# A change to a kernel

A Trainium2 kernel in raw Bass. Each change is traced through the code before it is run; then its result is given, and at the end why.

## The inputs

From the reference program:

~~~python
kernel_name = 'mk_flamingo_gated_d1_seqx_r8_4a3878'
~~~

The reference program's inputs, by name, type and shape:

~~~text
x: float32 [16, 128, 128]
ctx_1024: float32 [16, 128, 128]
g_xattn: float32 [1]
g_ffn: float32 [1]
L0_xattn_Wq: float32 [128, 128]
L0_xattn_bq: float32 [128]
L0_xattn_Wk: float32 [128, 128]
L0_xattn_bk: float32 [128]
L0_xattn_Wv: float32 [128, 128]
L0_xattn_bv: float32 [128]
L0_xattn_Wo: float32 [128, 128]
L0_xattn_bo: float32 [128]
L0_ffn_gate_w: float32 [128, 8]
L0_ffn_gate_b: float32 [8]
L0_ffn_w1: float32 [8, 128, 512]
L0_ffn_b1: float32 [8, 512]
L0_ffn_w2: float32 [8, 512, 128]
L0_ffn_b2: float32 [8, 128]
~~~

## The kernel

This version passes the check below. Parts that the changes do not touch are left out, as marked.

~~~python
import numpy as np
import concourse.bass as bass
from concourse import mybir
from contextlib import ExitStack
SEQS, QLEN, D = 16, 128, 128
HEADS, HD = 16, 8
EXPERTS, HID = 8, 512
TOKENS = SEQS * QLEN
P = 128
CHUNK = 4
CT = CHUNK * QLEN
CHUNKS = SEQS // CHUNK
# ... lines 13 to 15 left out
HALVES = 2
# ... lines 17 to 22 left out
CAP = TOKENS + P
TILES = TOKENS // P + EXPERTS - 1
# ... lines 25 to 30 left out
GROUP = CHUNK
GROUPS = SEQS // GROUP
EARLY = -(-((SEQS - GROUP) * QLEN - EXPERTS * (P - 1)) // P)
LATE = TILES - EARLY
FIRST_PACK = (("wk", D), ("bk", 1), ("wq", D), ("bq", 1), ("ident", P), ("bv", 1))
VALUE_PACK = (("wv", D),)
LATE_PACK = (("wo", D), ("wog", EXPERTS), ("gate_w", EXPERTS), ("centre", P), ("wo_rows", D), ("bo_col", 1),
             ("expert_no", EXPERTS), ("region", EXPERTS), ("upto", EXPERTS * EXPERTS), ("tiles_no", TILES),
# ... lines 39 to 42 left out
def build(nc, io):
    fp32, bf16 = mybir.dt.float32, mybir.dt.bfloat16
    i32, u32 = mybir.dt.int32, mybir.dt.uint32
    ALU, ACT, AX = mybir.AluOpType, mybir.ActivationFunctionType, mybir.AxisListType
    ds = bass.ds
    rows_dram = nc.dram_tensor("rows_dram", [EXPERTS * CAP + P, RW], fp32, kind="Internal").ap()
    with ExitStack() as ctx:
# ... lines 50 to 65 left out
        (_, wog, gate_w, centre, wo_rows, bo_col, expert_no, region, upto, tiles_no, token_no, row_no, spare) = (
            field("late", LATE_PACK, n) for n, _ in LATE_PACK)
        upto = upto.rearrange("p (e f) -> p e f", e=EXPERTS)
        identb, before = (field("half", HALF_PACK, n) for n, _ in HALF_PACK)
# ... lines 70 to 77 left out
        routed = sb("routed", [P, SEQS, RW])
        ctxT = sb("ctxT", [P, TOKENS])
# ... lines 80 to 95 left out
        probs = [sb(f"probs{u}", [P, HALVES, 2, CHUNK, P]) for u in range(2)]
        oT = [sb(f"oT{u}", [P, HALVES, P]) for u in range(2)]
# ... lines 98 to 101 left out
        logit, top, shifted, escore, hit = (sb(n, E3) for n in ("logit", "top", "shifted", "escore", "hit"))
        found = sb("found", E3, u32)
        best2 = sb("best2", [P, SEQS, 2])
        chosenb = [sb(f"chosenb{g}", [P, GROUP + 1, EXPERTS], bf16) for g in range(GROUPS)]
# ... lines 106 to 108 left out
        count_i = sb("count_i", [P, EXPERTS], i32)
        full, ends, adjust, left, behind = (sb(n, [P, EXPERTS]) for n in ("full", "ends", "adjust", "left", "behind"))
        done = sb("done", [P, EXPERTS + 1])
        tab8 = sb("tab8", [P, EXPERTS, EXPERTS])
        past = sb("past", [P, LATE, EXPERTS])
        tile_e, tile_r, tile_at, tile_end = (sb(n, [P, LATE]) for n in ("tile_e", "tile_r", "tile_at", "tile_end"))
        bases, limit, limit_step = sb("bases", [P, GROUPS, EXPERTS]), sb("limit", [P, EXPERTS + 1]), sb("limit_step", [P, EXPERTS])
# ... lines 116 to 118 left out
        tab = sb("tab", [1, 2 * TILES], i32)
        R, LOADS = 6, 12
        assert EARLY < R
# ... lines 122 to 134 left out
        pairs = [ctx.enter_context(nc.psum_tensor(f"pair{i}", [P, 2 * CT], fp32)) for i in range(3)]
        act_bank, dve_bank = (ctx.enter_context(nc.psum_tensor(f"bank{i}", [P, CT], fp32)) for i in (6, 7))
        bank = [pair[:, k * CT:(k + 1) * CT] for pair in pairs for k in range(2)]
        bank += [act_bank[:, :], dve_bank[:, :]]
        pv_out = act_bank[:, 0:HALVES * P].rearrange("p (t q) -> p t q", t=HALVES)
        heads_turned = act_bank[:, 256:384]
        max_turned = act_bank[0:4 * PAIRS, 384:384 + P // 2].bitcast(bf16)
        pv_turned = dve_bank[:, 0:HALVES * P]
        projected = dve_bank[:, 256:256 + XW]
        gate_x = dve_bank[:, 392:392 + CHUNK * EXPERTS]
        ranks = dve_bank[:, 424:424 + (GROUP + 1) * EXPERTS].rearrange("p (t e) -> p t e", e=EXPERTS)
# ... lines 146 to 166 left out
        s_s2, s_exp, s_pv, s_ot, s_ott = (sem(n) for n in (
# ... lines 168 to 171 left out
        s_shift, s_gexp, s_oh, s_rank, s_routed = (sem(n) for n in (
            "gate_logits_shifted", "gate_exp_ready", "choice_ready", "ranks_ready", "row_places_ready"))
        s_scat, s_scat_last = sem("first_rows_scattered"), sem("last_rows_scattered")
        s_base = sem("next_group_bases_ready")
# ... lines 176 to 179 left out
        s_out = sem("results_stored")
# ... lines 181 to 184 left out
        class Order:
            def __init__(self, eng, s):
                self.eng, self.sem, self.n, self.at = eng, s, 0, {}
            def after(self, ins):
                self.mark(ins, None)
                self.eng.wait_ge(self.sem, self.n)
            def mark(self, ins, what):
                self.n += 1
                ins.then_inc(self.sem, 1)
                self.at[what] = self.n
            def need(self, what):
                self.eng.wait_ge(self.sem, self.at[what])
# ... lines 197 to 212 left out
        def pair_uses():
            for n in range(SEQS):
                q, _, s, _, _ = items(n)
                for t in range(HALVES):
                    if s is not None:
                        yield "shifted", s, t
# ... lines 219 to 222 left out
                if n in FRONT_Q:
                    yield "q", FRONT_Q[n], 0
        uses = list(pair_uses())
        home = {use: k % 3 for k, use in enumerate(uses)}
        ahead = {use: uses[k - 3] if k >= 3 else ("start", k, 0) for k, use in enumerate(uses)}
        for k, s in enumerate(range(SEQS - LAG_S2, SEQS)):
            for t, last in enumerate((("score", SEQS - 1, 0), ("shifted", SEQS - LAG_S2 - 1, 1))):
                home["shifted", s, t] = home[last]
                ahead["shifted", s, t] = ("shifted", s - 1, t) if k else last
        spare_pair = home["score", SEQS - 1, 1]
# ... lines 233 to 238 stand in the diff
                return bank[{"k": (0, 3), "q": (2, 5)}[n][c]]
            return bank[2 * home[n, c, 0]]
        def turned_bank(c):
            return bank[(1, 4)[c]] if c < 2 else bank[2 * home["k", c, 0] + 1]
        def value_bank(c):
            return bank[6] if c < 2 else bank[2 * home["q", c, 0] + 1]
        def group(g):
            return slice(g * GROUP, (g + 1) * GROUP)
        def out_place(t):
            if t < EARLY - 1:
                return bank[6][:, t * D:(t + 1) * D]
            return bank[5 + (t - EARLY + 1) % 2][:, 0:D]
        block = ctx.enter_context(nc.Block())
        @block.sync
        def _(sp):
# ... lines 254 to 257 left out
            def slots(c):
                zeros = io["zeros"].to_broadcast([2 * HD, PAIRS * CT])
# ... lines 260 to 288 left out
            def padding():
                sp.dma_start(b2g[:, :, :].rearrange("p e d -> p (e d)"), io["b2"].to_broadcast([P, EXPERTS * D])).then_inc(s_b2, 16)
                sp.wait_ge(s_late, 16)
                fronts = rows_dram[0:EXPERTS * CAP, :].rearrange("(e r) w -> r e w", r=CAP)[0:P]
                sp.dma_start(fronts, spare.unsqueeze(1).to_broadcast([P, EXPERTS, RW])).then_inc(s_spare, 16)
                sp.dma_start(rows_dram[EXPERTS * CAP:EXPERTS * CAP + P, :], spare).then_inc(s_spare, 16)
# ... lines 295 to 306 left out
            def load_tile(t):
                first = sp.value_load(tab[0:1, TILES + t:TILES + t + 1], min_val=0, max_val=EXPERTS * CAP)
# ... lines 309 to 311 left out
            sp.wait_ge(s_scat, 16 * (SEQS - GROUP))
            for t in range(EARLY):
# ... lines 314 to 316 left out
            sp.wait_ge(s_scat_last, 16 * GROUP)
            for t in range(EARLY, TILES):
                load_tile(t)
            sp.wait_ge(s_out, 16 * TILES)
        @block.gpsimd
        def _(pool):
            order = Order(pool, s_pool)
            G = nc.gpsimd
            order.after(G.memset(power[:, :], -0.5))
# ... lines 326 to 329 left out
            def powers(c):
# ... lines 331 to 333 left out
                order.after(G.tensor_tensor(shift[:, chunk(c)], mv[:, chunk(c), 0], rstd[:, chunk(c)], ALU.mult))
                order.after(G.tensor_scalar(shift[:, chunk(c)], shift[:, chunk(c)], -1.0, 0.0, ALU.mult, ALU.add))
                G.tensor_tensor(std[:, chunk(c)], veps[:, chunk(c)], rstd[:, chunk(c)], ALU.mult).then_inc(s_shift1, 1)
            def normalise(c):
                wait(pool, s_xt, c - RING + 1)
                for b in range(CHUNK):
                    at = c * CHUNK + b
                    ins = G.tensor_scalar(xn[c % RING][:, b, :], x[:, at, 0:D], rstd[:, at:at + 1], shift[:, at:at + 1],
                                          ALU.mult, ALU.add)
                ins.then_inc(s_xn["pool"], 1)
            def lower_parts(n, c):
# ... lines 345 to 347 left out
                order.after(G.tensor_copy(part[n][c % RING][:, 1, :], rest[n][c % RING][:, :]))
                G.tensor_tensor(part[n][c % RING][:, 2, :], rest[n][c % RING][:, :], part[n][c % RING][:, 1, :], ALU.subtract)\
                 .then_inc(s_low[n], 1)
            def add_bias(c):
                if c == 0:
                    pool.wait_ge(s_gates, 1)
                    pool.wait_ge(s_wog, 1)
                    order.after(G.tensor_tensor(box, box, gates[:, 0:1].to_broadcast([P, XW]), ALU.mult))
                pool.wait_ge(s_xg, c + 1)
                G.tensor_tensor(x[:, chunk(c), :], x[:, chunk(c), :], box.unsqueeze(1).to_broadcast([P, CHUNK, XW]), ALU.add)\
# ... lines 358 to 361 left out
            def scatter(seqs):
                for t in seqs:
                    pool.wait_ge(s_routed, t // GROUP + 1)
                    pool.indirect_dma_start(rows_dram, bass.IndirectOffsetOnAxis(ap=rowpos[:, t:t + 1], axis=0),
                                            routed[:, t, :], None).then_inc(s_scat if t < SEQS - GROUP else s_scat_last, 16)
            def split_max(n):
                pool.wait_ge(s_mx, HALVES * (n + 1))
                wait(pool, s_mt, n - 1)
                order.after(G.tensor_copy(nmax[n % 2][:, :, 0, :], smax[n % 2][:, :, :]))
                G.tensor_tensor(nmax[n % 2][:, :, 1, :], smax[n % 2][:, :, :], nmax[n % 2][:, :, 0, :], ALU.subtract)\
                 .then_inc(s_nm, 1)
            def gate_b2():
                pool.wait_ge(s_b2, 16)
                G.tensor_scalar(b2g[:, :, :].rearrange("p e d -> p (e d)"), b2g[:, :, :].rearrange("p e d -> p (e d)"),
                                gates[:, 1:2], 0.0, ALU.mult, ALU.add).then_inc(s_b2g, 1)
# ... lines 377 to 406 left out
            split_max(12)
            gate_b2()
            powers2(1)
            split_max(13)
            scatter((0, 1))
            split_max(14)
            scatter((2,))
            split_max(15)
            scatter((3,))
            powers2(2)
# ... lines 417 to 422 stand in the diff
                pool.wait_ge(s_tile[t % LOADS], 16 * (t // LOADS + 1))
                G.tensor_tensor(token[:, t:t + 1], rows[t][:, TOKEN_AT:TOKEN_AT + 1].bitcast(i32), again[:, t:t + 1], ALU.add)\
                 .then_inc(s_token, 1)
            find_tokens(0)
            for t in range(TILES):
                if t + 1 < TILES:
                    find_tokens(t + 1)
# ... lines 430 to 436 stand in the diff
            act.dma_start(packs["first"][:, :], io["first"]).then_inc(s_first, 16)
            act.dma_start(ctxT[:, 0:CT], io["ctxT"][:, 0:CT]).then_inc(s_cin[0], 16)
            act.wait_ge(s_ones, 1)
            A(junk[:, :], onesb[:, 0:1], ACT.Exp)
            act.dma_start(packs["value"][:, :], io["value"]).then_inc(s_wv, 16)
            act.dma_start(packs["late"][:, :], io["late"]).then_inc(s_late, 16)
            act.dma_start(packs["row"][:, :], io["row"].to_broadcast([P, packs["row"].shape[1]])).then_inc(s_row, 16)
            act.dma_start(packs["half"][:, :], io["half"]).then_inc(s_half, 16)
            act.wait_ge(s_first, 16)
            def high(n, c):
# ... lines 447 to 483 left out
            A(act_bank[:, :].rearrange("p (k d) -> p k d", d=P), spare[:, 0:P].unsqueeze(1).to_broadcast([P, CHUNK, P]), ACT.Copy)\
                .then_inc(s_azero, 1)
            def exponent(s, t):
                if t == 0:
                    wait(act, s_pv, s - 1)
                act.wait_ge(s_s2, HALVES * s + t + 1)
                A(probs[s % 2][:, t].rearrange("p h g q -> p (h g q)"), pairs[home["shifted", s, t]][:, :], ACT.Exp,
                  scale=HD ** -0.5).then_inc(s_exp, 1)
            def gate_exp(g):
                act.wait_ge(s_shift, g + 1)
                A(escore[:, group(g), :], shifted[:, group(g), :], ACT.Exp).then_inc(s_gexp, 1)
# ... lines 495 to 505 left out
            for n in range(SEQS):
# ... lines 507 to 525 left out
                if n - 1 in ROUTE:
                    gate_exp(ROUTE[n - 1])
# ... lines 528 to 536 left out
            act.wait_ge(s_ht, 12)
            act.wait_ge(s_mt, 16)
            copy_max(15, late_max)
            copy_heads(11, late_heads)
            exponent(13, 1)
            act.wait_ge(s_pv, 13)
            copy_sums(12)
            exponent(14, 0)
            act.wait_ge(s_pv, 14)
            copy_sums(13)
            act.wait_ge(s_ht, 13)
# ... lines 548 to 559 stand in the diff
            copy_heads(14, late_heads)
            act.wait_ge(s_ht, 16)
            copy_heads(15, late_heads)
            def copy_w1(t):
                e = act.value_load(tab[0:1, t:t + 1], min_val=0, max_val=EXPERTS - 1)
                A(w1cur[t % R], wexp[:, ds(e, 1), HC * D:WROW].rearrange("p a w -> p (a w)"), ACT.Copy).then_inc(s_w1, 1)
            def scale_rows(t):
                act.wait_ge(s_tile[t % LOADS], 16 * (t // LOADS + 1))
                wait(act, s_tt, t - R + 1)
                A(scaled[t % R], rows[t][:, 0:D], ACT.Identity, bias=rows[t][:, SHIFT_AT:SHIFT_AT + 1],
                  scale=rows[t][:, SCALE_AT:SCALE_AT + 1]).then_inc(s_z, 1)
            def turn_rows(t):
                act.wait_ge(s_tt, t + 1)
                wait(act, s_up, t - R + 1)
                A(rowsT[t % R], bank[0][:, 0:P], ACT.Copy).then_inc(s_ttc, 1)
            def relu(t):
                act.wait_ge(s_up, t + 1)
                wait(act, s_down, t - R + 1)
                for c in range(HC if t < EARLY else HC - 1):
                    ins = A(hidT[t % R][:, c, :], bank[1 + t % 2][:, c * P:(c + 1) * P], ACT.Relu,
# ... lines 580 to 583 left out
            for t in range(EARLY):
                copy_w1(t)
                if t == 1:
                    gate_exp(GROUPS - 1)
            scale_rows(0)
            for t in range(TILES + 1):
                if t + 1 < TILES and t + 1 != EARLY:
                    scale_rows(t + 1)
# ... lines 592 to 595 left out
                if t + 1 == EARLY:
                    scale_rows(t + 1)
        @block.vector
        def _(dve):
# ... lines 600 to 603 left out
            for g in range(GROUPS):
                V.memset(chosenb[g][:, GROUP, :], 0.0)
            V.memset(done[:, EXPERTS:EXPERTS + 1], 0.0)
            V.memset(again[:, 0:EARLY], 0)
            V.memset(limit[:, EXPERTS:EXPERTS + 1], float(EXPERTS * CAP + P))
            V.memset(routed[:, :, SCALE_AT:RW], 0.0)
            def first_stats(c):
# ... lines 611 to 613 left out
                order.after(ins)
                for b in range(c * CHUNK, (c + 1) * CHUNK):
                    ins = V.bn_aggr(mv[:, b, :], stats[:, b, :])
                order.after(ins)
                V.tensor_scalar(veps[:, chunk(c)], mv[:, chunk(c), 1], EPS, None, ALU.add).then_inc(s_veps, 1)
            def take_rest(n, c):
                dve.wait_ge(s_high[n], c + 1)
                wait(dve, s_low[n], c - RING + 1)
                V.scalar_tensor_tensor(out=rest[n][c % RING][:, :], in0=front_bank(n, c), scalar=bk if n == "k" else bq,
                                       in1=part[n][c % RING][:, 0, :], op0=ALU.add, op1=ALU.subtract).then_inc(s_rest[n], 1)
            def low_part(n):
                dve.wait_ge(s_mid[n], 1)
                V.tensor_tensor(part[n][0][:, 2, :], rest[n][0][:, :], part[n][0][:, 1, :], ALU.subtract).then_inc(s_low[n], 1)
            def x_gate(c, where):
                V.tensor_tensor(x[:, chunk(c), D:XW], where.rearrange("p (t e) -> p t e", e=EXPERTS),
                                std[:, chunk(c)].unsqueeze(2).to_broadcast([P, CHUNK, EXPERTS]), ALU.mult).then_inc(s_xg, 1)
            first_stats(0)
            dve.wait_ge(s_rstd, 1)
            for b in range(CHUNK - 1):
                ins = V.tensor_scalar(xn[0][:, b, :], x[:, b, 0:D], mv[:, b, 0:1], rstd[:, b:b + 1], ALU.subtract, ALU.mult)
# ... lines 634 to 638 left out
            V.tensor_copy(gwc[:, :], bank[7][:, 0:EXPERTS]).then_inc(s_gwc, 1)
# ... lines 640 to 647 left out
            def first_gates():
                dve.wait_ge(s_gox, 1)
                V.tensor_copy(wog, bank[7][:, 8:16])
                dve.wait_ge(s_row, 16)
                V.tensor_copy(bog, bank[7][:, 16:24]).then_inc(s_wog, 1)
                dve.wait_ge(s_shift1, 2)
                x_gate(0, bank[7][:, 64:96])
                x_gate(1, bank[7][:, 96:128])
                dve.wait_ge(s_gates, 1)
            turned = pv_turned.rearrange("p (j w) -> p j w", w=32)[:, :, 0:VZ].rearrange("p j (r d) -> p j r d", r=2)
            def maxima(q, t):
                if t == 0:
                    wait(dve, s_nm, q - 1)
                dve.wait_ge(s_s1, HALVES * q + t + 1)
                V.reduce_max(smax[q % 2][:, :, CHUNK * t:CHUNK * (t + 1)],
                             pairs[home["score", q, t]][:, :].rearrange("p (h g k) -> p h g k", h=2, g=CHUNK), axis=AX.X)\
# ... lines 664 to 670 left out
            def second_veps(g):
                dve.wait_ge(s_ag2, GROUP * (g + 1))
                V.tensor_scalar(veps2[:, group(g)], mv2[:, group(g), 1], EPS, None, ALU.add).then_inc(s_veps2, 1)
            GE = [P, GROUP, EXPERTS]
            def wide(a):
                return a.unsqueeze(2).to_broadcast(GE)
            def all_rows(a):
                return a.unsqueeze(1).to_broadcast(GE)
            def scale_logits(g):
                dve.wait_ge(s_rstd2, g + 1)
                of = group(g)
                order.mark(V.tensor_tensor(logit[:, of, :], routed[:, of, D:XW], wide(rstd2[:, of]), ALU.mult), "logit")
            def bias_logits(g):
                of = group(g)
                order.need("logit")
                order.mark(V.tensor_tensor(logit[:, of, :], logit[:, of, :], all_rows(gate_b), ALU.add), "logit")
            def sort_logits(g):
                order.need("logit")
                for t in range(g * GROUP, (g + 1) * GROUP):
                    ins = V.max(top[:, t, :], logit[:, t, :])
                order.mark(ins, "top")
            def shift_logits(g):
                of = group(g)
                order.need("top")
                V.tensor_tensor(shifted[:, of, :], top[:, of, :], top[:, of, 0:1].to_broadcast(GE), ALU.subtract)\
                 .then_inc(s_shift, 1)
            def find_experts(g):
                order.need("top")
                for t in range(g * GROUP, (g + 1) * GROUP):
                    ins = V.max_index(found[:, t, :], top[:, t, :], logit[:, t, :])
                order.mark(ins, "found")
            def take_best(g):
                of = group(g)
                order.need("found")
                order.mark(V.tensor_copy(best2[:, of, :], found[:, of, 0:2]), "best")
            def how_far_apart(g):
                of = group(g)
                order.need("best")
                order.mark(V.tensor_tensor(apart[:, of], best2[:, of, 1], best2[:, of, 0], ALU.subtract), "apart")
            def take_lead(g):
                of = group(g)
                dve.wait_ge(s_gexp, g + 1)
                order.need("apart")
                order.mark(V.scalar_tensor_tensor(out=lead[:, of], in0=escore[:, of, 1], scalar=0.0, in1=apart[:, of],
                                                  op0=ALU.is_gt, op1=ALU.mult), "lead")
            def pick_later(g):
                of = group(g)
                order.need("lead")
                order.mark(V.scalar_tensor_tensor(out=pickno[:, of], in0=lead[:, of], scalar=0.0, in1=best2[:, of, 0],
                                                  op0=ALU.max, op1=ALU.add), "pick")
            def mark_choice(g):
                order.need("pick")
                V.tensor_tensor(chosenb[g][:, 0:GROUP, :], all_rows(expert_no), wide(pickno[:, group(g)]), ALU.is_equal)\
                 .then_inc(s_oh, 1)
            def sum_scores(g):
                of = group(g)
                V.reduce_sum(esum[:, of], escore[:, of, :], axis=AX.X)
                V.scalar_tensor_tensor(out=w_a[:, of], in0=lead[:, of], scalar=0.0, in1=escore[:, of, 1],
                                       op0=ALU.is_gt, op1=ALU.mult)
                order.mark(V.scalar_tensor_tensor(out=w_b[:, of], in0=lead[:, of], scalar=0.0, in1=escore[:, of, 0],
                                                  op0=ALU.is_le, op1=ALU.mult), "sums")
            def invert_sums(g):
                of = group(g)
                order.need("sums")
                V.reciprocal(erec[:, of], esum[:, of])
                order.mark(V.tensor_tensor(weight[:, of], w_a[:, of], w_b[:, of], ALU.add), "weight")
            def weigh_rows(g):
                of = group(g)
                order.need("weight")
                order.mark(V.tensor_tensor(weight[:, of], weight[:, of], erec[:, of], ALU.mult), "weight")
            def scale_rows(g):
                of = group(g)
                order.need("weight")
                order.mark(V.tensor_tensor(routed[:, of, SCALE_AT], weight[:, of], rstd2[:, of], ALU.mult), "scale")
            def shift_rows(g):
                of = group(g)
                order.need("scale")
                V.scalar_tensor_tensor(out=routed[:, of, SHIFT_AT], in0=mv2[:, of, 0], scalar=-1.0, in1=routed[:, of, SCALE_AT],
                                       op0=ALU.mult, op1=ALU.mult)
# ... lines 750 to 755 left out
                take_best(g)
                how_far_apart(g)
            def weigh(g):
                take_lead(g)
                pick_later(g)
                mark_choice(g)
                sum_scores(g)
                invert_sums(g)
                weigh_rows(g)
                scale_rows(g)
# ... lines 766 to 772 stand in the diff
            def keep_chosen(g):
                of = group(g)
                order.need("hit")
                order.mark(V.tensor_tensor(hit[:, of, :], hit[:, of, :], chosenb[g][:, 0:GROUP, :], ALU.mult), "hit")
            def sum_places(g):
                of = group(g)
                order.need("hit")
                order.mark(V.reduce_sum(place[:, of], hit[:, of, :], axis=AX.X), "place")
            def round_places(g):
                of = group(g)
                order.need("place")
                V.tensor_copy(rowpos[:, of], place[:, of]).then_inc(s_routed, 1)
            def to_places(g):
                add_bases(g)
                keep_chosen(g)
                sum_places(g)
                round_places(g)
            E88 = [P, EXPERTS, EXPERTS]
            def past_ends(tiles, of_each):
                shape = [P, tiles, EXPERTS]
                order.after(V.tensor_tensor(tab8[:, :, :], upto, of_each.unsqueeze(1).to_broadcast(E88), ALU.mult))
                order.after(V.reduce_sum(ends[:, :], tab8[:, :, :], axis=AX.X))
                order.after(V.tensor_tensor(past[:, 0:tiles, :], ends[:, :].unsqueeze(1).to_broadcast(shape),
                                            tiles_no[:, 0:tiles].unsqueeze(2).to_broadcast(shape), ALU.is_le))
                order.after(V.reduce_sum(tile_e[:, 0:tiles], past[:, 0:tiles, :], axis=AX.X))
                if tiles == LATE:
                    V.tensor_tensor(past_limit[:, :, :], past[:, :, :], limit_step[:, :].unsqueeze(1).to_broadcast(shape), ALU.mult)
# ... lines 800 to 815 stand in the diff
                order.after(V.tensor_scalar(behind[:, :], behind[:, :], float(EARLY), 0.0, ALU.add, ALU.max))
                order.after(V.tensor_tensor(done[:, 0:EXPERTS], behind[:, :], full[:, :], ALU.min))
                order.after(V.tensor_tensor(behind[:, :], done[:, 1:EXPERTS + 1], done[:, 0:EXPERTS], ALU.subtract))
                V.tensor_scalar(first_at[:, :], done[:, 0:1], float(P), float(P), ALU.mult, ALU.add)
            def late_table():
                dve.wait_ge(s_base, GROUPS)
                V.tensor_tensor(limit_step[:, :], limit[:, 1:EXPERTS + 1], limit[:, 0:EXPERTS], ALU.subtract)
                order.after(V.scalar_tensor_tensor(out=count_i[:, :], in0=limit[:, 0:EXPERTS], scalar=float(P - 1), in1=region,
                                                   op0=ALU.add, op1=ALU.subtract))
                order.after(V.tensor_scalar(count_i[:, :], count_i[:, :], 7, None, ALU.arith_shift_right))
                order.after(V.tensor_copy(left[:, :], count_i[:, :]))
                order.after(V.tensor_tensor(left[:, :], left[:, :], done[:, 0:EXPERTS], ALU.subtract))
                order.after(V.tensor_tensor(adjust[:, :], behind[:, :], left[:, :], ALU.subtract))
                order.after(V.tensor_scalar(adjust[:, :], adjust[:, :], float(P), float(CAP), ALU.mult, ALU.add))
                past_ends(LATE, left[:, :])
                order.after(V.tensor_scalar(tile_at[:, :], tiles_no[:, 0:LATE], float(P), first_at[:, 0:1], ALU.mult, ALU.add))
                order.after(V.tensor_tensor(tile_r[:, :], tile_at[:, :], tile_r[:, :], ALU.add))
                order.after(V.reduce_sum(tile_end[:, :], past_limit[:, :, :], axis=AX.X))
                order.after(V.tensor_scalar(tile_end[:, :], tile_end[:, :], limit[:, 0:1], -float(P), ALU.add, ALU.add))
                V.tensor_scalar(tab[:, EARLY:TILES], tile_e[0:1, :], float(EXPERTS - 1), None, ALU.min)
                V.tensor_tensor(tab[:, TILES + EARLY:2 * TILES], tile_r[0:1, :], tile_end[0:1, :], ALU.min).then_inc(s_tabb, 1)
                order.after(V.tensor_tensor(tile_at[:, :], tile_r[:, :], tile_end[:, :], ALU.subtract))
                V.tensor_scalar(again[:, EARLY:TILES], tile_at[:, :], row_no, float(TOKENS), ALU.is_gt, ALU.mult).then_inc(s_again, 1)
            def weighted_heads(v):
# ... lines 840 to 842 left out
                V.tensor_tensor(heads_out[:, :, :, :], turned[:, :, :, 0:HD],
                                rsum[:, :, :].unsqueeze(3).to_broadcast([P, PAIRS, 2, HD]), ALU.mult).then_inc(s_norm, 1)
            def add_x(h, projected=projected):
                dve.wait_ge(s_xb, h // CHUNK + 1)
                V.scalar_tensor_tensor(out=routed[:, h, 0:XW], in0=projected, scalar=gates[:, 0:1], in1=x[:, h, :],
                                       op0=ALU.mult, op1=ALU.add).then_inc(s_x1, 1)
            for n in range(SEQS):
# ... lines 850 to 862 left out
                if g3 is not None:
                    keep_chosen(g3)
                    scale_rows(g3)
# ... lines 866 to 869 left out
                if g3 is not None:
                    sum_places(g3)
                    shift_rows(g3)
# ... lines 873 to 879 left out
                if g2 is not None:
                    sum_scores(g2)
                if g3 is not None:
                    round_places(g3)
# ... lines 884 to 889 left out
                if g2 is not None:
                    invert_sums(g2)
# ... lines 892 to 903 left out
                if n in PLACE:
                    dve.wait_ge(s_rank, PLACE[n] + 1)
# ... lines 906 to 915 left out
                if g2 is not None:
                    add_bases(g2)
                    weigh_rows(g2)
# ... lines 919 to 922 left out
            weigh_rows(1)
            moments(10)
            gather_moments(10)
            dve.wait_ge(s_rank, 2)
            add_bases(1)
            scale_rows(1)
            dve.wait_ge(s_wo, 12)
            add_x(11, late_projected)
            keep_chosen(1)
            shift_rows(1)
            moments(11)
            sum_places(1)
            gather_moments(11)
            round_places(1)
# ... lines 937 to 942 left out
            dve.wait_ge(s_wo, 13)
            add_x(12, late_projected)
            bias_logits(2)
            moments(12)
            sort_logits(2)
            gather_moments(12)
            shift_logits(2)
            find_experts(2)
            take_best(2)
            how_far_apart(2)
# ... lines 953 to 987 stand in the diff
            dve.wait_ge(s_rank, GROUPS)
            to_places(GROUPS - 1)
            late_table()
            def expert_of(t):
                return dve.value_load(tab[0:1, t:t + 1], min_val=0, max_val=EXPERTS - 1)
            def copy_w1(t, e):
                wait(dve, s_up, t - R + 1)
                wait(dve, s_ra, t - R + 1)
                V.tensor_copy(w1cur[t % R], wexp[:, ds(e, 1), HC * D:WROW].rearrange("p a w -> p (a w)")).then_inc(s_w1, 1)
            def add_b2(t, e):
                dve.wait_ge(s_tile[t % LOADS], 16 * (t // LOADS + 1))
                V.tensor_tensor(result[t], rows[t][:, 0:D], b2g[:, ds(e, 1), :].rearrange("p a d -> p (a d)"), ALU.add)\
                 .then_inc(s_xb2, 1)
            def relu(t):
# ... lines 1002 to 1004 left out
                V.tensor_scalar(hidT[t % R][:, c, :], bank[3 + t % 2][:, 0:P], w1cur[t % R][:, HID + c:HID + c + 1], 0.0,
                                ALU.add, ALU.max).then_inc(s_rv, 1)
            def add_out(t):
                dve.wait_ge(s_down, max(t + 1, EARLY - 1))
                dve.wait_ge(s_xb2, t + 1)
                V.scalar_tensor_tensor(out=result[t], in0=out_place(t), scalar=gates[:, 1:2], in1=result[t],
                                       op0=ALU.mult, op1=ALU.add).then_inc(s_res, 1)
            dve.wait_ge(s_tabb, 1)
            dve.wait_ge(s_b2g, 1)
            dve.wait_ge(s_w1, EARLY)
            AHEAD = 2
            for t in range(EARLY, EARLY + AHEAD):
                copy_w1(t, expert_of(t))
            for t in range(EARLY + AHEAD):
                add_b2(t, expert_of(t))
            for t in range(EARLY):
                add_out(t)
            for t in range(EARLY + AHEAD, TILES + 3):
                if EARLY <= t - 2 < TILES:
                    relu(t - 2)
                if EARLY <= t - 3 < TILES:
# ... lines 1026 to 1031 left out
        def _(pe):
# ... lines 1033 to 1052 left out
            def keep_warm(times, where=bank[5]):
                for k in range(times):
                    M(where, onesb[:, :], onesb[:, 0:1].to_broadcast([P, CT]), start=True, stop=True)
            pe.wait_ge(s_ones, 1)
            keep_warm(WARM)
            pe.wait_ge(s_first, 16)
            project_k(0)
            keep_warm(6)
# ... lines 1061 to 1063 left out
            keep_warm(3)
            project_q(0)
            pe.wait_ge(s_late, 16)
            M(bank[7][:, 0:EXPERTS], centre, gate_w, start=True, stop=True).then_inc(s_gwp, 1)
# ... lines 1068 to 1071 left out
            M(bank[7][:, 8:16], wo_rows, gwc[:, :], start=True, stop=True)
            M(bank[7][:, 16:24], bo_col.to_broadcast([P, P]), gwc[:, :], start=True, stop=True)
            gate_of_x(0, bank[7][:, 64:96])
            pe.wait_ge(s_xn["pool"], 1)
            turn_x(1)
            keep_warm(3)
# ... lines 1078 to 1080 left out
            def pair_free(use):
                kind, k, t = ahead[use]
                if kind == "score":
                    pe.wait_ge(s_mx, HALVES * k + t + 1)
                elif kind == "shifted":
                    pe.wait_ge(s_exp, HALVES * k + t + 1)
# ... lines 1087 to 1101 left out
            def scores(q, t):
# ... lines 1103 to 1108 left out
                out = pairs[home["score", q, t]]
# ... lines 1110 to 1112 left out
                        ins = M(out[:, at:at + P], qst[rows64(hp), c, g, u], kst[rows64(hp), c, g, u], start=True, stop=True)
                ins.then_inc(s_s1, 1)
            def shifted_scores(s, t):
                c, u = seq_of(s)
                if t == 0:
                    pe.wait_ge(s_mrow[s % 4], 16 * (s // 4 + 1))
                pair_free(("shifted", s, t))
                out = pairs[home["shifted", s, t]]
                for g in range(CHUNK * t, CHUNK * (t + 1)):
                    for hp in range(2):
# ... lines 1123 to 1129 stand in the diff
                    ins = M(ranks[:, b + 1:, :], onesb[:, :], chosenb[g][:, b:b + 1, :].to_broadcast([P, GROUP - b, EXPERTS]),
                            start=False, stop=b == GROUP - 1)
                ins.then_inc(s_rank, 1)
            def weigh_values(v, pv_out=pv_out):
                pe.wait_ge(s_exp, HALVES * (v + 1))
                pe.wait_ge(s_vc, v // CHUNK + 1)
                for half in range(HALVES):
                    for r in range(2):
                        for j in range(CHUNK):
                            ins = M(pv_out[32 * j:32 * j + VZ, half, :], vall[:, v, CHUNK * half + j, VZ * r:VZ * (r + 1)],
# ... lines 1140 to 1147 left out
            def turn_sums(v):
                pe.wait_ge(s_ot, v + 1)
                for half in range(HALVES):
# ... lines 1151 to 1155 left out
            for n in range(SEQS):
# ... lines 1157 to 1175 left out
                if n == 0:
                    pe.wait_ge(s_vc, 1)
                    project_v(1)
                    gate_of_x(1, bank[7][:, 96:128]).then_inc(s_gox, 1)
# ... lines 1180 to 1191 left out
                if v is not None or h is not None or n in FRONT_G or n in PLACE:
# ... lines 1193 to 1196 left out
                    wait(pe, s_base, len([k for k in PLACE if k < n]))
# ... lines 1198 to 1203 left out
                if n in PLACE:
                    rank(PLACE[n])
            shifted_scores(13, 0)
            shifted_scores(13, 1)
            pe.wait_ge(s_mx, HALVES * SEQS)
# ... lines 1209 to 1216 left out
            rank(1)
# ... lines 1218 to 1220 left out
            pe.wait_ge(s_base, 2)
            turn_sums(12)
            weigh_values(13)
            pe.wait_ge(s_mtc, 16)
            turn_heads(12, late_heads)
            turn_sums(13)
            pe.wait_ge(s_x1, 12)
            project_out(12, late_projected)
            shifted_scores(15, 0)
            turn_heads(13, late_heads)
# ... lines 1231 to 1245 stand in the diff
            project_out(14, late_projected)
            pe.wait_ge(s_htc, 15)
            turn_heads(15, late_heads)
            pe.wait_ge(s_x1, 15)
            project_out(15, late_projected)
            pe.wait_ge(s_ot, 16)
# ... lines 1252 to 1260 stand in the diff
                wait(pe, s_ttc, t)
                T(bank[0][:, 0:P], scaled[t % R], ident).then_inc(s_tt, 1)
            def up(t):
                pe.wait_ge(s_ttc, t + 1)
                pe.wait_ge(s_w1, t + 1)
                wait(pe, s_ra, t - 1)
                wait(pe, s_rv, t - 1 - EARLY)
                for c in range(HC):
                    out = bank[1 + t % 2][:, c * P:(c + 1) * P] if t < EARLY or c < HC - 1 else bank[3 + t % 2][:, 0:P]
                    ins = M(out, w1cur[t % R][:, c * P:(c + 1) * P], rowsT[t % R], start=True, stop=True)
                ins.then_inc(s_up, 1)
            def down(t):
                if t == EARLY:
                    pe.wait_ge(s_tabb, 1)
                e = pe.value_load(tab[0:1, t:t + 1], min_val=0, max_val=EXPERTS - 1)
                if t >= EARLY:
                    pe.wait_ge(s_res, t - 1)
                    pe.wait_ge(s_rv, t - EARLY + 1)
# ... lines 1279 to 1290 left out
def kernel(x, ctx_1024, g_xattn, g_ffn, L0_xattn_Wq, L0_xattn_bq, L0_xattn_Wk, L0_xattn_bk, L0_xattn_Wv, L0_xattn_bv,
# ... lines 1292 to 1303 left out
    spare[:, TOKEN_AT] = np.full(P, TOKENS, np.int32).view(f)
    minus = np.zeros((2 * HD, PAIRS * CT), ml_dtypes.bfloat16)
    minus[0:2 * HD:4] = -1
    values = {
        "wq": by_parity(a["wq"]).T, "wk": by_parity(a["wk"]).T, "wv": a["wv"].T, "wo": a["wo"].T,
        "wog": np.zeros((D, EXPERTS), f), "wo_rows": a["wo"], "bo_col": a["bo"][:, None], "bog": np.zeros((1, EXPERTS), f),
        "centre": (np.eye(D) - np.full((D, D), 1 / D)).astype(f),
# ... lines 1311 to 1314 left out
        "expert_no": np.tile(e.astype(f), (P, 1)), "region": np.tile((e * CAP + P).astype(f), (P, 1)),
        "upto": np.tile((e[None, :] <= e[:, None]).astype(f).reshape(1, -1), (P, 1)),
        "tiles_no": np.tile(np.arange(TILES, dtype=f), (P, 1)),
# ... lines 1318 to 1320 left out
    arrays = {
        **{n: np.concatenate([values[k] for k, _ in fields], axis=1)
           for n, fields in (("first", FIRST_PACK), ("value", VALUE_PACK), ("late", LATE_PACK), ("half", HALF_PACK), ("row", ROW_PACK))},
        "zeros": np.zeros((1, PAIRS * CT), ml_dtypes.bfloat16), "minus": minus, "b2": a["b2"].reshape(1, -1),
        "x": a["x"].transpose(1, 0, 2), "ctxT": a["ctx"].transpose(2, 0, 1).reshape(D, TOKENS),
        "wexp": np.concatenate([a["w2"].reshape(EXPERTS, HC, P, D).transpose(0, 2, 1, 3).reshape(EXPERTS, P, HC * D), a["w1"],
                                a["b1"].reshape(EXPERTS, HC, P).transpose(0, 2, 1)], axis=2).reshape(EXPERTS * P, WROW),
# ... lines 1328 to 1334 left out
    io["out"] = nc.dram_tensor("out", [TOKENS, D], mybir.dt.float32, kind="ExternalOutput").ap()
# ... lines 1336 to 1338 left out
~~~

## The check

Each version is built for the chip and then run in the instruction-level simulator with its race detector on. The run must end, and the outputs must be finite and agree with the reference within bounds. A version can fail by a data race, a semaphore race, a deadlock, NaN or inf, wrong values, a read of memory that it has not written, or a refusal by the build. The simulator fills memory that was never written with NaN and refuses most reads of bytes that still belong to an earlier tile. The race detector takes semaphore waits and drains, with what follows from them, as order. Queue order serves between TensorE's matmuls and transposes, except in the row-tile case below; on another engine it does not order a compute instruction's write after an earlier compute instruction's read, whatever the distance. It also counts as data races, when nothing orders them, two engines on one PSUM bank and 32-partition quadrant, reads included; two matmuls from different row tiles of one tiling mode into one bank and quadrant; and two Pool instructions in which different Q7 cores both read or both write the same 16 partitions, the cores being counted from each operand's start partition. A wait on an engine's compute instruction covers its earlier compute instructions. Most reads of SBUF or PSUM bytes last written under another tensor's name are refused, padding included.

## Change 1, to the kernel above

~~~diff
--- before.py
+++ after.py
@@ -233,6 +233,7 @@
         assert sorted({home["shifted", SEQS - 1, 0], home["shifted", SEQS - 1, 1], spare_pair}) == [0, 1, 2]
         late_turned, late_projected = bank[2 * spare_pair], bank[2 * spare_pair + 1][:, 0:XW]
         late_sums = bank[2 * home["shifted", SEQS - 1, 0]][:, 0:HALVES * P].rearrange("p (t q) -> p t q", t=HALVES)
+        late_ranks = bank[2 * home["shifted", SEQS - 1, 0] + 1][:, 0:(GROUP + 1) * EXPERTS].rearrange("p (t e) -> p t e", e=EXPERTS)
         late_heads, late_max = late_turned[:, 0:P], late_turned[0:4 * PAIRS, P:P + P // 2].bitcast(bf16)
         def front_bank(n, c):
             if c < 2:
@@ -417,6 +418,7 @@
             scatter((4, 5, 6, 7, 8, 9, 10, 11))
             powers2(3)
             scatter((12, 13, 14, 15))
+            last_token = pool.to_reg(TOKENS - 1)
             def find_tokens(t):
                 if t == EARLY:
                     pool.wait_ge(s_again, 1)
@@ -430,7 +432,7 @@
                 pool.wait_ge(s_token, t + 1)
                 pool.wait_ge(s_res, t + 1)
                 pool.indirect_dma_start(io["out"], bass.IndirectOffsetOnAxis(ap=token[:, t:t + 1].bitcast(u32), axis=0), result[t], None,
-                                        bounds_check=TOKENS - 1, oob_is_err=False).then_inc(s_out, 16)
+                                        bounds_check=last_token, oob_is_err=False).then_inc(s_out, 16)
         @block.scalar
         def _(act):
             A = nc.scalar.activation
@@ -548,12 +550,12 @@
             copy_heads(12, late_heads)
             exponent(14, 1)
             exponent(15, 0)
+            gate_exp(2)
             exponent(15, 1)
             act.wait_ge(s_pv, 15)
             copy_sums(14)
             act.wait_ge(s_ht, 14)
             copy_heads(13, late_heads)
-            gate_exp(2)
             act.wait_ge(s_pv, 16)
             copy_sums(15, late_sums)
             act.wait_ge(s_ht, 15)
@@ -766,7 +768,7 @@
                 shift_rows(g)
             def base(g):
                 return region if g == 0 else bases[:, g, :] if g < GROUPS else limit[:, 0:EXPERTS]
-            def add_bases(g):
+            def add_bases(g, ranks=ranks):
                 of = group(g)
                 order.mark(V.tensor_tensor(hit[:, of, :], ranks[:, 0:GROUP, :], all_rows(base(g)), ALU.add), "hit")
                 V.tensor_tensor(base(g + 1), ranks[:, GROUP, :], base(g), ALU.add).then_inc(s_base, 1)
@@ -800,16 +802,46 @@
                 order.after(V.tensor_tensor(past[:, 0:tiles, :], past[:, 0:tiles, :],
                                             adjust[:, :].unsqueeze(1).to_broadcast(shape), ALU.mult))
                 order.after(V.reduce_sum(tile_r[:, 0:tiles], past[:, 0:tiles, :], axis=AX.X))
-            def early_counts():
+            def count_rows():
                 dve.wait_ge(s_base, GROUPS - 1)
-                order.after(V.tensor_tensor(count_i[:, :], base(GROUPS - 1), region, ALU.subtract))
-                order.after(V.tensor_scalar(count_i[:, :], count_i[:, :], 7, None, ALU.arith_shift_right))
-                order.after(V.tensor_copy(full[:, :], count_i[:, :]))
-                order.after(V.tensor_scalar(adjust[:, :], full[:, :], -float(P), float(CAP), ALU.mult, ALU.add))
-            def early_table():
-                past_ends(EARLY, full[:, :])
-                V.tensor_scalar(tab[:, 0:EARLY], tile_e[0:1, 0:EARLY], float(EXPERTS - 1), None, ALU.min)
-                order.after(V.tensor_scalar(tile_at[:, 0:EARLY], tiles_no[:, 0:EARLY], float(P), float(P), ALU.mult, ALU.add))
+                order.mark(V.tensor_tensor(count_i[:, :], base(GROUPS - 1), region, ALU.subtract), "count")
+            def count_tiles():
+                order.need("count")
+                order.mark(V.tensor_scalar(count_i[:, :], count_i[:, :], 7, None, ALU.arith_shift_right), "count")
+            def count_full():
+                order.need("count")
+                order.mark(V.tensor_copy(full[:, :], count_i[:, :]), "full")
+            def adjust_starts():
+                order.need("full")
+                order.mark(V.tensor_scalar(adjust[:, :], full[:, :], -float(P), float(CAP), ALU.mult, ALU.add), "adjust")
+            def spread_full():
+                order.mark(V.tensor_tensor(tab8[:, :, :], upto, full[:, :].unsqueeze(1).to_broadcast(E88), ALU.mult), "ends")
+            def sum_ends():
+                order.need("ends")
+                order.mark(V.reduce_sum(ends[:, :], tab8[:, :, :], axis=AX.X), "ends")
+            early_shape = [P, EARLY, EXPERTS]
+            def mark_past():
+                order.need("ends")
+                order.mark(V.tensor_tensor(past[:, 0:EARLY, :], ends[:, :].unsqueeze(1).to_broadcast(early_shape),
+                                           tiles_no[:, 0:EARLY].unsqueeze(2).to_broadcast(early_shape), ALU.is_le), "past")
+            def number_experts():
+                order.need("past")
+                order.mark(V.reduce_sum(tile_e[:, 0:EARLY], past[:, 0:EARLY, :], axis=AX.X), "tile_e")
+            def step_past():
+                order.need("tile_e")
+                order.need("adjust")
+                order.mark(V.tensor_tensor(past[:, 0:EARLY, :], past[:, 0:EARLY, :],
+                                           adjust[:, :].unsqueeze(1).to_broadcast(early_shape), ALU.mult), "past")
+                order.mark(V.tensor_scalar(tile_at[:, 0:EARLY], tiles_no[:, 0:EARLY], float(P), float(P), ALU.mult, ALU.add), "tile_at")
+            def sum_steps():
+                order.need("past")
+                order.mark(V.reduce_sum(tile_r[:, 0:EARLY], past[:, 0:EARLY, :], axis=AX.X), "tile_r")
+            def write_experts():
+                order.mark(V.tensor_scalar(tab[:, 0:EARLY], tile_e[0:1, 0:EARLY], float(EXPERTS - 1), None, ALU.min), "tab")
+            def write_starts():
+                order.need("tile_at")
+                order.need("tile_r")
+                order.need("tab")
                 V.tensor_tensor(tab[:, TILES:TILES + EARLY], tile_at[0:1, 0:EARLY], tile_r[0:1, 0:EARLY], ALU.add).then_inc(s_taba, 1)
             def early_done():
                 order.after(V.tensor_tensor(behind[:, :], full[:, :], ends[:, :], ALU.subtract))
@@ -953,35 +985,45 @@
             take_lead(2)
             pick_later(2)
             mark_choice(2)
+            sum_scores(2)
+            dve.wait_ge(s_rank, 3)
+            add_bases(2, late_ranks)
+            invert_sums(2)
+            keep_chosen(2)
+            weigh_rows(2)
+            sum_places(2)
+            scale_rows(2)
+            shift_rows(2)
+            round_places(2)
             dve.wait_ge(s_ott, 15)
-            dve.wait_ge(s_rank, 3)
             weighted_heads(14)
-            add_bases(2)
-            sum_scores(2)
-            keep_chosen(2)
-            invert_sums(2)
-            sum_places(2)
+            count_rows()
             dve.wait_ge(s_wo, 14)
             add_x(13, late_projected)
-            weigh_rows(2)
+            count_tiles()
             moments(13)
-            scale_rows(2)
+            count_full()
             gather_moments(13)
-            shift_rows(2)
-            round_places(2)
+            adjust_starts()
+            spread_full()
             dve.wait_ge(s_ott, 16)
             weighted_heads(15)
+            sum_ends()
             dve.wait_ge(s_wo, 15)
             add_x(14, late_projected)
+            mark_past()
             moments(14)
+            number_experts()
             gather_moments(14)
-            early_counts()
+            step_past()
+            sum_steps()
             dve.wait_ge(s_wo, 16)
             add_x(15, late_projected)
+            write_experts()
             moments(SEQS - 1)
+            write_starts()
             gather_moments(SEQS - 1)
             second_veps(GROUPS - 1)
-            early_table()
             choose(GROUPS - 1)
             early_done()
             weigh(GROUPS - 1)
@@ -1123,7 +1165,7 @@
                         at = CT * hp + P * (g % CHUNK)
                         ins = M(out[:, at:at + P], kst[rows64(hp), c, g, u], qst[rows64(hp), c, g, u], start=True, stop=True)
                 ins.then_inc(s_s2, 1)
-            def rank(g):
+            def rank(g, ranks=ranks):
                 pe.wait_ge(s_oh, g + 1)
                 M(ranks, before, chosenb[g][:, :, :], start=True, stop=False)
                 for b in range(GROUP):
@@ -1231,15 +1273,15 @@
             shifted_scores(15, 1)
             pe.wait_ge(s_ot, 14)
             weigh_values(14)
+            pe.wait_ge(s_exp, HALVES * 15 + 1)
+            rank(2, late_ranks)
             weigh_values(15, late_sums)
             pe.wait_ge(s_norm, 14)
             turn_sums(14)
-            rank(2)
             pe.wait_ge(s_x1, 13)
             project_out(13, late_projected)
             pe.wait_ge(s_htc, 14)
             turn_heads(14, late_heads)
-            pe.wait_ge(s_base, 3)
             pe.wait_ge(s_norm, 15)
             turn_sums(15)
             pe.wait_ge(s_x1, 14)
@@ -1252,9 +1294,8 @@
             pe.wait_ge(s_veps2, GROUPS)
             keep_warm(12, bank[2 * home["shifted", SEQS - 1, 0]])
             pe.wait_ge(s_x1, SEQS)
-            pe.wait_ge(s_routed, GROUPS - 1)
             rank(GROUPS - 1)
-            keep_warm(5, bank[2 * home["shifted", SEQS - 1, 0]])
+            keep_warm(2, bank[2 * home["shifted", SEQS - 1, 0]])
             pe.wait_ge(s_wexp, 16 * EXPERTS)
             def turn_rows(t):
                 pe.wait_ge(s_z, t + 1)
~~~

### Trace

1. The hunks, in order.
 - `late_ranks`: an alias of 40 fp32 columns in bank `2*home["shifted",15,0]+1`.
 - Pool: `last_token = pool.to_reg(TOKENS - 1)` becomes the bounds check of the output scatter.
 - ACT: `gate_exp(2)` moves up between `exponent(15, 0)` and `exponent(15, 1)`.
 - `add_bases` gains a `ranks` argument.
 - `early_counts` and `early_table` are split into twelve functions using named marks; they touch count_i, full, adjust, tab8, ends, past, tile_e, tile_at, tile_r, tab and s_taba.
 - DVE tail: group 2 routing moves before `weighted_heads(14)`, and the table pieces are interleaved with heads 14 and 15.
 - PE: `rank` gains an argument. `rank(2, late_ranks)` moves before `weigh_values(15)` behind `s_exp >= 31`. The waits `s_base >= 3` and `s_routed >= 3` go, and keep_warm drops from 5 to 2.

2. Which bank holds late_ranks? Call the pair of `shifted 15,0` h0, that of `shifted 15,1` h1, and the third `spare_pair`. The printed assert makes them 0, 1, 2 in some order. late_sums occupies bank 2*h0, late_ranks bank 2*h0+1, late_turned and late_projected the spare pair. 5*8 = 40 columns are 160 B of 2 KiB. The name is still that of the same `pair` tensor, so no read crosses tensor names.

3. Can `rank(2, late_ranks)` overwrite shifted scores of sequence 15? `exponent(15,0)` reads all of pairs[h0]. PE waits `s_exp, HALVES * 15 + 1` = 31, which is exactly that exponent (values 2*s+t+1). `exponent(15,1)` may run beside the rank, but it reads h1, another pair. The PE writes of `shifted_scores(15,0)` come earlier on the same queue. No overlap remains.

4. Accumulation: the first matmul has `start=True` over the 40 columns and the next four use `start=False` on `ranks[:, b+1:, :]`. The Trainium skill's PSUM page says the first matmul clears bits only in its own 2 KiB bank over the quadrants written. `weigh_values(15, late_sums)` follows in bank 2*h0, so it cannot clear these bits, and no start in this bank lies between the five.

5. DVE read: `dve.wait_ge(s_rank, 3)` precedes `add_bases(2, late_ranks)`, and s_rank reaches 3 only with the third rank. Who writes bank 2*h0+1 afterwards? keep_warm uses bank 2*h0. The expert phase uses banks 0 to 5, but follows `pe.wait_ge(s_x1, SEQS)`. `add_x(15)` follows `add_bases(2)` on DVE, so value 16 covers the read. While DVE reads bank 2*h0+1, weigh_values(15) writes bank 2*h0: different banks.

6. Is bank 7 exposed by the removed `s_base >= 3`? That wait guarded the old read of rank(2) in bank 7. Now the last reader of `ranks` there before rank(3) is `add_bases(1)`, covered by the remaining `pe.wait_ge(s_base, 2)`. turn_sums(14) waits `s_norm >= 14` and turn_sums(15) waits `s_norm >= 15`, closing the reads by weighted_heads(13) and (14). rank(3) waits `s_x1 >= 16`, after weighted_heads(15) on DVE. The removed `s_routed >= 3` is implied too: `round_places(2)` now stands far before add_x(15).

7. Does the earlier gate_exp(2) close a cycle? ACT stands at it after s_exp 31. It needs s_shift 3, so DVE must pass `s_wo >= 13`. PE issues `project_out(12)` before `shifted_scores(15,0)`, which exponent(15,0) itself needs, and its input copy_heads(12) is before exponent(14,1) on ACT. add_x(12) and shift_logits(2) then need nothing from ACT beyond that point. s_shift reaches 3 and gate_exp(2) runs.

8. PE at the new rank: weigh_values(14) needs s_exp 30, given by exponent(14,1). Then s_exp 31 arrives before gate_exp(2), and `s_oh >= 3` comes from mark_choice(2), which needs only s_gexp 3. DVE waits s_rank 3 before s_ott 15, while PE issues rank(2) before turn_sums(14): matching order. weigh_values(15) needs s_exp 32, after gate_exp(2) on ACT. turn_sums(14) needs copy_sums(14), whose `s_pv >= 15` has been supplied. No ring forms. The body of weighted_heads(13) call's surroundings, lines 937 to 942, is left out; its position before mark_choice(2) follows from s_norm 14 being due before turn_sums(14) in the earlier order.

9. Group 2 on DVE. pick_later waits for "lead", so sum_scores(2) may read it. invert_sums needs "sums"; keep_chosen needs "hit"; weigh_rows needs "weight", whose mark also follows the reciprocal; sum_places needs "hit"; scale_rows needs "weight"; shift_rows needs "scale"; round_places needs "place". shift_rows now precedes round_places, whose s_routed increment therefore covers scale and shift for the scatter. `base(3)` is bases[:,3,:] since 3 < GROUPS.

10. Table chain. EARLY = ceil((1536-1016)/128) = 5, TILES = 23, LATE = 18, so shapes [P,5,8] fit. count_rows waits s_base 3, set by add_bases(2). count_tiles and count_full each need "count"; adjust_starts needs "full", and spread_full, directly after it, is covered by that wait. sum_ends needs tab8's "ends" mark; mark_past needs the newer "ends" mark. number_experts needs "past".

11. step_past overwrites past in place: was its reader done? It needs "tile_e", the mark of that reduction, and "adjust". sum_steps needs the new "past". write_experts reads tile_e, already waited for in step_past. write_starts needs tile_at, tile_r and tab before incrementing s_taba, so both halves of the early table are finished at that increment.

12. Later reuse of scratch, since DVE queue order does not order a write after a read. early_done reads full and ends, both waited for. past_ends(LATE) rewrites tab8 (reader's "ends" waited), ends (reader "past" waited, early_done's by `after`), past (reader "tile_r" waited), and tile_e (reader "tab" waited). tile_r and tile_at are read by write_starts, which carries only s_taba; the `order.after` waits in early_done and late_table are on later DVE instructions and cover it. count_i and adjust close likewise.

13. Could the moved pieces break moments and gather_moments, whose bodies are left out? moments(10) and gather_moments(10) already stand adjacent, so the pair needs no filler between them. A hidden mark sharing a new key cannot be excluded or shown.

14. Pool: last_token is made once before the scatters and holds 2047. The Trainium skill does not say whether a bounds check takes a register; the value is unchanged and nothing printed rewrites it.

15. No fault appears. The riskiest new access is the rank(2) write into the pair that exponent(15,0) reads, closed by `pe.wait_ge(s_exp, HALVES * 15 + 1)`, with the later reuse closed by `pe.wait_ge(s_x1, SEQS)`. The residual risk is the register operand. The forecast is that the version passes.

Verdict before the run: it passes the check (chance of passing: 88 in 100).

### Result

The version passed the check. It also gave the right result on a Trainium2 chip.

## Why change 1 passed

A near version failed with a data race:

~~~text
RaceCondition: Single-core race (core 0)
READ(routed) without proper synchronization with prior op WRITE(routed) which is DVE instruction #256, but this READ is only synchronized with DVE instructions through #255. The current op is SDMA packets on SWDGE queue 0 (qPoolDynamic) engines 0,1,2,3,4,5,6,7,8,9,10,11,12,13,14,15 (#8 on engine 0).
[cut]
~~~

From that version to this one:

~~~diff
--- before.py
+++ after.py
@@ -994,6 +994,6 @@
             sum_places(2)
             scale_rows(2)
+            shift_rows(2)
             round_places(2)
-            shift_rows(2)
             dve.wait_ge(s_ott, 15)
             weighted_heads(14)
~~~

Moving group 2's routing earlier could most easily have broken the handover to the Pool scatter. `scatter` waits `pool.wait_ge(s_routed, t // GROUP + 1)` and then reads all of `routed[:, t, :]`, including the SHIFT_AT column that `shift_rows` writes without any semaphore increment of its own. Only the increment in `round_places(2)` publishes it, and a wait on an engine's compute instruction covers its earlier compute instructions (the check's stated rule), not its later ones. This version keeps `shift_rows(2)` before `round_places(2)`.

The near version swaps the two. The message says the SWDGE read of `routed` is synchronized through DVE instruction #255 while the write is #256. Likely #255 is the `rowpos` copy in `round_places(2)`, #256 the write in `shift_rows(2)`, and the reader a group 2 scatter.

The other risk, `rank(2, late_ranks)` writing the pair that `exponent(15,0)` reads, is closed by `pe.wait_ge(s_exp, HALVES * 15 + 1)`, which is 31. `pe.wait_ge(s_x1, SEQS)` holds back later use of that bank. A version without these waits was not run.

The trace in hindsight. The forecast was right. Step 9 decided it, naming the exact cover that the near version loses; steps 3, 5 and 6 closed the bank moves. Step 5 is false in "The expert phase uses banks 0 to 5": `out_place` also gives `bank[6]`, so 0 to 6; the conclusion stands. Step 9 is right that shift_rows precedes round_places, but its "now" suggests a change: the removed lines had that order already. EARLY = 5, TILES = 23, LATE = 18 and the s_exp values 30, 31 and 32 recount correctly. Step 8's place for weighted_heads(13) and step 13 rested on left-out lines, step 14 on an unknown of the builder. The pass settles the register bound and shows no deadlock or race from the hidden parts.

To carry over. When instructions are interleaved anew around a semaphore increment, list every field that the waiting DMA reads and check that each writer on that engine, especially one with no increment of its own, still stands before the increment.
